# A change to a kernel

A Trainium2 kernel in raw Bass. Each change is traced through the code before it is run; then its result is given, and at the end why.

## The inputs

From the reference program:

~~~python
kernel_name = 'mk_decoder_postln_d1_seqx_r8_ba1f30'
~~~

The reference program's inputs, by name, type and shape:

~~~text
x: float32 [32, 64, 512]
ctx_4096: float32 [32, 64, 512]
L0_attn_q_codes: int32 [512, 4096]
L0_attn_q_scales: float32 [4, 4096]
L0_attn_k_codes: int32 [512, 1024]
L0_attn_k_scales: float32 [4, 1024]
L0_attn_v_codes: int32 [512, 1024]
L0_attn_v_scales: float32 [4, 1024]
L0_attn_o_codes: int32 [4096, 512]
L0_attn_o_scales: float32 [32, 512]
L0_ffn_Wg: float32 [1376, 512]
L0_ffn_Wu: float32 [1376, 512]
L0_ffn_Wd: float32 [512, 1376]
L0_ffn_ag: float32 [1376]
L0_ffn_au: float32 [1376]
L0_ffn_ad: float32 [512]
~~~

## The kernel

This version passes the check below. Parts that the changes do not touch are left out, as marked.

~~~python
import numpy as np
from contextlib import ExitStack
import concourse.bass as bass
from concourse import mybir
F32 = mybir.dt.float32
F16 = mybir.dt.float16
BF16 = mybir.dt.bfloat16
I32 = mybir.dt.int32
ALU = mybir.AluOpType
ACT = mybir.ActivationFunctionType
AX = mybir.AxisListType
P = 128
BATCH, SEQ, HID = 32, 64, 512
NH, NKV, HD = 32, 8, 128
REP = NH // NKV
TOK = BATCH * SEQ
TILES = TOK // P
KC = HID // P
QKV = (REP + 2) * HD
ROT = (REP + 1) * HD
GROUP_W = KC * QKV + REP * HID
CHUNK = 640
# ... lines 23 to 28 stand in the diff
FFN_W = 2 * KC * INTER + IC * HID
FCH = UNITS // STEP - TILES // STEP
WSCALE = 64.0
EPS = 1e-5
def in_range(n, lo, hi):
    return not isinstance(n, int) or lo <= n < hi
def last(end, step):
    return end - step + 1
def above(n, count):
    return not isinstance(n, int) or count > 0
def attention(nc, keep, x_nat, x_t, w_codes, w_scales, cos_d, sin_d, mask_d, ident_d, ffn_d):
    acc, xth, xtl, ffn_w, ident = keep["acc"], keep["xth"], keep["xtl"], keep["ffn_w"], keep["ident"]
    with ExitStack() as ctx:
        def sb(name, shape, dt):
            return ctx.enter_context(nc.sbuf_tensor(name, shape, dt))
        def pb(name, cols):
            return ctx.enter_context(nc.psum_tensor(name, [P, cols], F32))
        def sem(name):
            return ctx.enter_context(nc.semaphore(name))
        wh = sb("wh", [P, 2 * GROUP_W], F16)
        wl = sb("wl", [P, 2 * GROUP_W], F16)
        codes = sb("codes", [P, 2, CHUNK], I32)
# ... lines 51 to 57 stand in the diff
        mask = sb("mask", [P, REP * P], BF16)
        identb = sb("identb", [P, P], BF16)
# ... lines 60 to 77 left out
        ps_s = pb("ps_s", 512)
        ps_p = pb("ps_p", 512)
# ... lines 80 to 86 stand in the diff
        consts = sem("consts")
        xth_ready, xtl_ready = sem("xth_ready"), sem("xtl_ready")
        w32_ready, wh_ready, wl_ready = sem("w32_ready"), sem("wh_ready"), sem("wl_ready")
        ffn_ready = sem("ffn_ready")
# ... lines 91 to 99 left out
        acc_added = sem("acc_added")
# ... lines 101 to 106 left out
        def _(sp):
# ... lines 108 to 116 left out
            for dst, src in ((cos, cos_d), (sin, sin_d), (mask32, mask_d), (ident, ident_d)):
                sp.dma_start(dst[:], src).then_inc(const_in, 16)
            sp.dma_start(acc[:], x_nat.rearrange("t p f -> p t f")).then_inc(x_in, 16)
            with sp.Fori(2, last(NKV * NCHUNK, 2), 2) as c:
                load_chunk(c, 0)
# ... lines 122 to 131 stand in the diff
                        pool.wait_ge(ffn_ready, load_ffn)
                    pool.dma_start(ffn32[:], ffn_d[bass.ds(load_ffn, 1), :, :].rearrange("a p f -> p (a f)")
                                   ).then_inc(ffn_in, 16)
                if in_range(n, 1, UNITS + 1):
                    pool.wait_ge(inv_ready, n)
                    if above(n, n - 1):
                        pool.wait_ge(p_t, n - 1)
                    nc.gpsimd.tensor_tensor(
                        probn[:], prob[:],
                        inv[:, 1 - par, :].unsqueeze(2).to_broadcast([P, REP, P]),
                        ALU.mult).then_inc(prob_ready, 1)
                if in_range(n, 0, UNITS):
                    pool.wait_ge(rot_parts, 2 * n + 2)
                    if above(n, n):
                        pool.wait_ge(qk_t, n)
                    nc.gpsimd.tensor_tensor(rot[:], rot_c[:], rot_s[:], ALU.add).then_inc(rotated, 1)
# ... lines 148 to 154 stand in the diff
                body(n0, False)
            slot(UNITS, 0, None)
        @block.scalar
        def _(act):
            act.wait_ge(const_in, 64)
            nc.scalar.activation(identb[:], ident[:], ACT.Copy)
            nc.scalar.activation(mask[:].rearrange("p (h k) -> p h k", h=REP),
                                 mask32[:].unsqueeze(1).to_broadcast([P, REP, P]), ACT.Copy).then_inc(consts, 1)
            def chunk_high(c, buf):
# ... lines 164 to 175 stand in the diff
                    if above(n, n - 1):
                        act.wait_ge(prob_ready, n - 1)
# ... lines 178 to 195 left out
                if in_range(n, 1, UNITS + 1):
                    act.wait_ge(pv_done, n)
                    nc.scalar.activation(oth[:, 1 - par, :], ps_o[:], ACT.Copy).then_inc(oth_ready, 1)
# ... lines 199 to 212 stand in the diff
                body(n0, False)
            slot(UNITS, 0, None, 0)
        @block.vector
        def _(dve):
            def dequantise(c, buf):
                dve.wait_ge(chunk_in[buf], c // 2 * 32 + 32)
                if above(c, c - 1):
                    dve.wait_ge(wh_ready, c - 1)
                    dve.wait_ge(wl_ready, c - 1)
                nc.vector.scalar_tensor_tensor(w32[:, buf, :], codes[:, buf, :], -8.0, scales[:, buf, :],
                                               ALU.add, ALU.mult).then_inc(w32_ready, 1)
            def chunk_low(c, buf):
                dve.wait_ge(wh_ready, c + 1)
# ... lines 226 to 243 stand in the diff
                                            AX.X, ALU.max, negate=True).then_inc(max_ready, 1)
                if chunk is not None:
                    if above(n, n):
                        dve.wait_ge(qkv_done, n)
                    if above(n, n - 2):
                        dve.wait_ge(out_done, n - 2)
# ... lines 250 to 260 stand in the diff
                if in_range(n, 0, UNITS):
                    dve.wait_ge(qkv_done, n + 1)
                    if above(n, n):
                        dve.wait_ge(rotated, n)
                    nc.vector.tensor_tensor(rot_c[:], ps_qkv[:, 0:ROT], cos[:], ALU.mult).then_inc(rot_parts, 1)
                    src = ps_qkv[:, 0:ROT].rearrange("p (i two) -> p two i", two=2)
# ... lines 267 to 280 left out
                if in_range(n, 1, UNITS + 1):
                    dve.wait_ge(oth_ready, n)
                    nc.vector.tensor_tensor(otl[:, 1 - par, :], ps_o[:], oth[:, 1 - par, :],
                                            ALU.subtract).then_inc(otl_ready, 1)
                if in_range(n, 0, UNITS):
                    dve.wait_ge(qkh_ready, n + 1)
# ... lines 287 to 311 stand in the diff
                            xh = xth[:, k, bass.ds(xcol(n), P)]
                            xl = xtl[:, k, bass.ds(xcol(n), P)]
# ... lines 314 to 324 left out
                def project(h):
                    if not in_range(n, 2, UNITS + 2):
                        return
                    if h == 0:
                        pe.wait_ge(otl_ready, n - 1)
                        if above(n, n - 2):
                            pe.wait_ge(acc_added, n - 2)
                    w = bass.ds(wcol(n + 2 * TILES - 2, KC * QKV + h * HID), HID)
                    oh = oth[:, par, h * P:(h + 1) * P]
                    nc.tensor.matmul(ps_out[:], oh, wh[:, w], start=(h == 0), stop=False)
                    nc.tensor.matmul(ps_out[:], oh, wl[:, w], start=False, stop=False)
                    m = nc.tensor.matmul(ps_out[:], otl[:, par, h * P:(h + 1) * P], wh[:, w],
                                         start=False, stop=(h == REP - 1))
                    if h == REP - 1:
                        m.then_inc(out_done, 1)
# ... lines 340 to 360 left out
                if in_range(n, 0, UNITS):
# ... lines 362 to 374 left out
                                             stop=(h == REP - 1))
# ... lines 376 to 398 stand in the diff
        dve.wait_ge(sem_dve, n)
    v, root, r, a = (work[:, i, :] for i in range(4))
    step(nc.vector.reciprocal(r, root), count + 1)
    step(nc.vector.tensor_tensor(a, r, r, ALU.mult), count + 2)
    step(nc.vector.tensor_tensor(root, a, v, ALU.mult), count + 3)
    step(nc.vector.tensor_scalar(a, root, -0.5, 1.5, ALU.mult, ALU.add), count + 4)
    step(nc.vector.tensor_tensor(rstd[:], r, a, ALU.mult), count + 5)
    return count + 5
def normalise(nc, out, tile, meanvar, rstd, t):
    mean = meanvar[:, bass.ds(t, 1), 0:1].rearrange("p a f -> p (a f)")
    return nc.vector.tensor_scalar(out, tile, mean, rstd[:, bass.ds(t, 1)], ALU.subtract, ALU.mult)
def cross_attention(nc, keep, ctx_nat, ctx_t):
    acc, ident = keep["acc"], keep["ident"]
    SCALE = float(SEQ) ** -0.5
    VC = SEQ + 1
    FILLS = 7
    with ExitStack() as ctx:
        def sb(name, shape, dt):
            return ctx.enter_context(nc.sbuf_tensor(name, shape, dt))
        def pb(name, cols, dt=F32):
# ... lines 419 to 425 stand in the diff
        identh = sb("identh", [P, P], F16)
        ct32 = sb("ct32", [P, 2, TOK], F32)
        vth = sb("vth", [P, KC, BATCH, VC], F16)
        vtl = sb("vtl", [P, KC, BATCH, SEQ], F16)
        ctx32 = sb("ctx32", [P, 2, HID], F32)
        q_pair = sb("q_pair", [P, 4, HID], F16)
        k_pair = sb("k_pair", [P, 4, HID], F16)
        q_high = sb("q_high", [P, 4, HID], F16)
        k_low = sb("k_low", [P, 4, HID], F16)
# ... lines 435 to 446 left out
        stat = sem("stat1")
        root = sem("root1")
        ct_in = [sem("ct_in0"), sem("ct_in1")]
        vth_ready, vtl_ready = sem("vth_ready"), sem("vtl_ready")
# ... lines 451 to 454 left out
        high_ready, low_ready = sem("high_ready"), sem("low_ready")
# ... lines 456 to 458 left out
        pv_done, inv_ready, un_ready, un_t, x_added = (
            sem("pv_done1"), sem("inv_ready1"), sem("un_ready"), sem("un_t"), sem("x_added"))
        def mine(b):
            return slice(0, SEQ) if b % 2 == 0 else slice(SEQ, P)
        def other(b):
            return slice(SEQ, P) if b % 2 == 0 else slice(0, SEQ)
        block = ctx.enter_context(nc.Block())
        def run(eng, slot, first, end):
            for s in range(first, 4):
                slot(s, s % 4)
            with eng.Fori(4, last(BATCH - 4, 4), 4) as s0:
                for j in range(4):
                    slot(s0 + j, j)
            for s in range(BATCH - 4, end):
                slot(s, s % 4)
        @block.sync
        def _(sp):
            for k in range(KC):
                if k >= 2:
                    sp.wait_ge(vtl_ready, k - 1)
                sp.dma_start(ct32[:, k % 2, :], ctx_t[k, :, :]).then_inc(ct_in[k % 2], 16)
            def load(t, buf):
                if above(t, 2 * t - 2):
                    sp.wait_ge(low_ready, 2 * t - 2)
                sp.dma_start(ctx32[:, buf, :], ctx_nat[bass.ds(t, 1), :, :].rearrange("a p f -> p (a f)")
                             ).then_inc(ctx_in[buf], 16)
            load(0, 0)
            load(1, 1)
            with sp.Fori(2, last(TILES, 2), 2) as t:
                load(t, 0)
                load(t + 1, 1)
        @block.gpsimd
        def _(pool):
# ... lines 492 to 498 left out
            def slot(s, j):
                if in_range(s, 2, BATCH + 2):
                    for mc in range(KC):
                        pool.wait_ge(ph_ready, (s - 2) * KC + mc + 1)
                        nc.gpsimd.tensor_tensor(pl[:, j % 2, mc, :], e32[:, mc % 2, :], ph[:, j % 2, mc, :],
                                                ALU.subtract).then_inc(pl_ready, 1)
            run(pool, slot, 0, BATCH + 2)
# ... lines 506 to 536 stand in the diff
                        if above(c, c - 1):
                            act.wait_ge(pl_ready, c - 1)
                        nc.scalar.activation(e32[:, mc % 2, :], ps_e[mc % 2][:], ACT.Exp,
                                             scale=SCALE).then_inc(exp_ready, 1)
                        if mc == 0 and above(s, s - 3):
# ... lines 542 to 559 stand in the diff
            norm(0)
# ... lines 561 to 577 stand in the diff
                if in_range(s, 1, BATCH + 1):
                    dve.wait_ge(parts_t, s)
                    b1 = (j - 1) % 4
                    at = other(b1).start
# ... lines 582 to 584 left out
                for mc in range(KC):
                    if in_range(s, 0, BATCH):
# ... lines 587 to 594 stand in the diff
                        dve.wait_ge(parts_t, s - 1)
                    nc.vector.tensor_copy(negmax_parts[:, j % 2, :, 0], negmax[:, j % 2, :]).then_inc(parts_ready, 1)
                    dve.wait_ge(parts_ready, 2 * s + 1)
                    nc.vector.tensor_tensor(negmax_parts[:, j % 2, :, 1], negmax[:, j % 2, :],
                                            negmax_parts[:, j % 2, :, 0], ALU.subtract).then_inc(parts_ready, 1)
                if j % 2 == 1 and in_range(s, 5, BATCH + 5):
                    t = (s - 5) // 2
# ... lines 602 to 607 stand in the diff
                    v = ps_v[b3 % 2][:, 0:KC * VC].rearrange("p (n c) -> p n c", n=KC)
                    nc.vector.reciprocal(inv[:, b3 % 2, :], v[:, :, SEQ]).then_inc(inv_ready, 1)
                    dve.wait_ge(inv_ready, s - 2)
                    at = SEQ * (b3 % 2)
                    nc.vector.tensor_tensor(un[:, b3 // 2, :, at:at + SEQ], v[:, :, 0:SEQ],
                                            inv[:, b3 % 2, :].unsqueeze(2).to_broadcast([P, KC, SEQ]),
                                            ALU.mult).then_inc(un_ready, 1)
            run(dve, slot, 0, BATCH + 4)
        @block.tensor
        def _(pe):
            pe.wait_ge(fills, FILLS)
            pe.wait_ge(ident_ready, 1)
            def attend(s, j, n):
# ... lines 621 to 631 left out
                for mc in range(KC):
                    full, part = out[:, n * VC:(n + 1) * VC], out[:, n * VC:n * VC + SEQ]
                    high = vth[:, mc, bass.ds(s - 3, 1), :].rearrange("p a c -> p (a c)")
# ... lines 635 to 683 left out
                attend(s, j, 3)
# ... lines 685 to 692 stand in the diff
    with ExitStack() as ctx:
        def sb(name, shape, dt):
# ... lines 695 to 729 stand in the diff
                                 ).then_inc(small_in, 16)
# ... lines 731 to 752 stand in the diff
                    act.wait_ge(gu_done, u + 1)
                    nc.scalar.activation(gate[0:r, par, :], ps_g[par][0:r, :], ACT.Silu,
# ... lines 755 to 856 stand in the diff
        def sb(name, shape, dt):
            return ctx.enter_context(nc.sbuf_tensor(name, shape, dt))
        keep = {
            "acc": sb("acc", [P, TILES, HID], F32),
            "xth": sb("xth", [P, KC, TOK], F16),
# ... lines 862 to 867 stand in the diff
        feed_forward(nc, keep, ag_d, au_d, ad_d, out_d)
# ... lines 869 to 883 left out
    rows = o.reshape(NKV, REP, -1, HID).transpose(0, 2, 1, 3)
# ... lines 885 to 897 left out
def kernel(x, ctx_4096, L0_attn_q_codes, L0_attn_q_scales, L0_attn_k_codes, L0_attn_k_scales,
# ... lines 899 to 919 left out
    for name, v in host.items():
        v = np.ascontiguousarray(v)
        arrays[f"in_{name}"] = v
        args[name] = nc.dram_tensor(f"in_{name}", v.shape, mybir.dt.from_np(v.dtype), kind="ExternalInput").ap()
    args["out_d"] = nc.dram_tensor("out_0", (TILES, P, HID), F32, kind="ExternalOutput").ap()
# ... lines 925 to 927 left out
~~~

## The check

Each version is built for the chip and then run in the instruction-level simulator with its race detector on. The run must end, and the outputs must be finite and agree with the reference within bounds. A version can fail by a data race, a semaphore race, a deadlock, NaN or inf, wrong values, a read of memory that it has not written, or a refusal by the build. The simulator fills memory that was never written with NaN and refuses most reads of bytes that still belong to an earlier tile.

## Change 1, to the kernel above

~~~diff
--- before.py
+++ after.py
@@ -23,6 +23,7 @@
 NCHUNK = GROUP_W // CHUNK
 UNITS = NKV * TILES
 STEP = 4
+XB = STEP * P
 INTER = 1376
 IC = -(-INTER // P)
 ILAST = INTER - (IC - 1) * P
@@ -51,7 +52,7 @@
         scales = sb("scales", [P, 2, CHUNK], F32)
         w32 = sb("w32", [P, 2, CHUNK], F32)
         ffn32 = sb("ffn32", [P, CHUNK], F32)
-        xt32 = sb("xt32", [P, TOK], F32)
+        xt32 = sb("xt32", [P, 2, KC, XB], F32)
         cos = sb("cos", [P, ROT], F32)
         sin = sb("sin", [P, ROT], F32)
         mask32 = sb("mask32", [P, P], F32)
@@ -80,7 +81,7 @@
         ps_o = pb("ps_o", 512)
         ps_out = pb("ps_out", 512)
         const_in = sem("const_in")
-        xt_in = sem("xt_in")
+        xt_in = [sem("xt_in0"), sem("xt_in1")]
         x_in = sem("x_in")
         chunk_in = [sem("chunk_in0"), sem("chunk_in1")]
         ffn_in = sem("ffn_in")
@@ -122,10 +123,13 @@
                 load_chunk(c + 1, 1)
         @block.gpsimd
         def _(pool):
-            pool.dma_start(xt32[:], x_t[0, :, :]).then_inc(xt_in, 16)
-            for k in range(1, KC):
-                pool.wait_ge(xtl_ready, k)
-                pool.dma_start(xt32[:], x_t[k, :, :]).then_inc(xt_in, 16)
+            def load_x(i):
+                if i >= 2:
+                    pool.wait_ge(xtl_ready, i - 1)
+                pool.dma_start(xt32[:, i % 2], x_t[:, :, i * XB:(i + 1) * XB].rearrange("k p c -> p k c")
+                               ).then_inc(xt_in[i % 2], 16)
+            load_x(0)
+            load_x(1)
             def slot(n, par, load_ffn):
                 if load_ffn is not None:
                     if above(n, load_ffn):
@@ -148,7 +152,10 @@
             def body(n0, ffn):
                 for j in range(STEP):
                     slot(n0 + j, j % 2, n0 // STEP if ffn and j == 0 else None)
-            body(0, True)
+            for j in range(STEP):
+                slot(j, j % 2, 0 if j == 0 else None)
+                if j + 2 < TOK // XB:
+                    load_x(j + 2)
             with pool.Fori(STEP, last(UNITS - TILES, STEP), STEP) as n0:
                 body(n0, True)
             with pool.Fori(UNITS - TILES, last(UNITS, STEP), STEP) as n0:
@@ -164,12 +171,13 @@
                 act.wait_ge(w32_ready, c + 1)
                 nc.scalar.activation(wh[:, bass.ds(c % (2 * NCHUNK) * CHUNK, CHUNK)], w32[:, buf, :],
                                      ACT.Copy, scale=WSCALE).then_inc(wh_ready, 1)
+            def x_high(i):
+                act.wait_ge(xt_in[i % 2], 16 * (i // 2 + 1))
+                nc.scalar.activation(xth[:, :, i * XB:(i + 1) * XB], xt32[:, i % 2], ACT.Copy).then_inc(xth_ready, 1)
             for c in range(NCHUNK):
                 chunk_high(c, c % 2)
-                if c % 2 == 1:
-                    k = c // 2
-                    act.wait_ge(xt_in, 16 * (k + 1))
-                    nc.scalar.activation(xth[:, k, :], xt32[:], ACT.Copy).then_inc(xth_ready, 1)
+                if c == 0:
+                    x_high(0)
             def slot(n, par, chunk, buf):
                 if in_range(n, 1, UNITS + 1):
                     act.wait_ge(max_ready, n)
@@ -199,14 +207,16 @@
                 if in_range(n, 0, UNITS):
                     act.wait_ge(qk_t, n + 1)
                     nc.scalar.activation(qkh[:], ps_qk[:, 0:ROT], ACT.Copy).then_inc(qkh_ready, 1)
-            def body(n0, chunks):
+            def body(n0, chunks, x_blocks=0):
                 for j in range(STEP):
                     slot(n0 + j, j % 2, n0 // 2 + NCHUNK + j // 2 if chunks and j % 2 == 0 else None, j // 2)
+                    if j + 1 < x_blocks:
+                        x_high(j + 1)
                     if chunks and j == 3:
                         act.wait_ge(ffn_in, n0 // STEP * 16 + 16)
                         nc.scalar.activation(ffn_w[:, bass.ds(n0 // STEP * CHUNK, CHUNK)], ffn32[:],
                                              ACT.Copy).then_inc(ffn_ready, 1)
-            body(0, True)
+            body(0, True, TOK // XB)
             with act.Fori(STEP, last(UNITS - TILES, STEP), STEP) as n0:
                 body(n0, True)
             with act.Fori(UNITS - TILES, last(UNITS, STEP), STEP) as n0:
@@ -226,18 +236,19 @@
                 at = bass.ds(c % (2 * NCHUNK) * CHUNK, CHUNK)
                 nc.vector.scalar_tensor_tensor(wl[:, at], w32[:, buf, :], WSCALE, wh[:, at],
                                                ALU.mult, ALU.subtract).then_inc(wl_ready, 1)
+            def x_low(i):
+                dve.wait_ge(xth_ready, i + 1)
+                at = slice(i * XB, (i + 1) * XB)
+                nc.vector.tensor_tensor(xtl[:, :, at], xt32[:, i % 2], xth[:, :, at],
+                                        ALU.subtract).then_inc(xtl_ready, 1)
             dequantise(0, 0)
             for c in range(NCHUNK):
                 if c + 1 < NCHUNK:
                     dequantise(c + 1, (c + 1) % 2)
                 chunk_low(c, c % 2)
-                if c % 2 == 1:
-                    k = c // 2
-                    dve.wait_ge(xth_ready, k + 1)
-                    nc.vector.tensor_tensor(xtl[:, k, :], xt32[:], xth[:, k, :],
-                                            ALU.subtract).then_inc(xtl_ready, 1)
-            dve.wait_ge(x_in, 16)
-            def slot(n, par, chunk, buf):
+                if c == 0:
+                    x_low(0)
+            def slot(n, par, chunk, buf, final=False):
                 if in_range(n, 1, UNITS + 1):
                     dve.wait_ge(scores, n)
                     nc.vector.tensor_reduce(negmax[:, 1 - par, :], ps_s[:].rearrange("p (h k) -> p h k", h=REP),
@@ -250,11 +261,16 @@
                     dequantise(chunk, buf)
                 if in_range(n, 3, UNITS + 3):
                     dve.wait_ge(out_done, n - 2)
+                    if isinstance(n, int) and n == 3:
+                        dve.wait_ge(x_in, 16)
                     if above(n, n - 3):
                         dve.wait_ge(acc_added, n - 3)
                     tile = acc[:, bass.ds((n + 2 * TILES - 3) % TILES, 1), :].rearrange("p a f -> p (a f)")
                     nc.vector.scalar_tensor_tensor(tile, ps_out[:], 1.0 / WSCALE, tile,
                                                    ALU.mult, ALU.add).then_inc(acc_added, 1)
+                    if final:
+                        dve.wait_ge(acc_added, n - 2)
+                        tile_statistics(nc, acc, keep["stats"], (n + 2 * TILES - 3) % TILES)
                 if in_range(n, 1, UNITS + 1):
                     dve.wait_ge(exp_ready, n)
                     nc.vector.reciprocal(inv[:, 1 - par, :], sums[:, 1 - par, :]).then_inc(inv_ready, 1)
@@ -287,25 +303,33 @@
                     nc.vector.tensor_tensor(qkl[:], ps_qk[:, 0:ROT], qkh[:], ALU.subtract).then_inc(qkl_ready, 1)
             def body(n0, chunks):
                 for j in range(STEP):
-                    slot(n0 + j, j % 2, n0 // 2 + NCHUNK + j // 2 if chunks and j % 2 == 0 else None, j // 2)
-            body(0, True)
+                    slot(n0 + j, j % 2, n0 // 2 + NCHUNK + j // 2 if chunks and j % 2 == 0 else None, j // 2,
+                         not chunks)
+            for j in range(STEP):
+                slot(j, j % 2, NCHUNK + j // 2 if j % 2 == 0 else None, j // 2)
+                if j + 1 < TOK // XB:
+                    x_low(j + 1)
             with dve.Fori(STEP, last(UNITS - TILES, STEP), STEP) as n0:
                 body(n0, True)
             with dve.Fori(UNITS - TILES, last(UNITS, STEP), STEP) as n0:
                 body(n0, False)
             for n in range(UNITS, UNITS + 3):
-                slot(n, n % 2, None, 0)
+                slot(n, n % 2, None, 0, True)
         @block.tensor
         def _(pe):
             pe.wait_ge(consts, 1)
             def slot(n, par):
                 if in_range(n, 0, UNITS):
-                    pe.wait_ge(wl_ready, n // TILES * NCHUNK + NCHUNK)
-                    if isinstance(n, int) and n == 0:
-                        pe.wait_ge(xtl_ready, KC)
+                    first = isinstance(n, int) and n == 0
+                    if first:
+                        pe.wait_ge(xtl_ready, 1)
+                    if not first:
+                        pe.wait_ge(wl_ready, n // TILES * NCHUNK + NCHUNK)
                     if above(n, n):
                         pe.wait_ge(vl_ready, n)
                     for k in range(KC):
+                        if first:
+                            pe.wait_ge(wl_ready, -(-(k + 1) * QKV // CHUNK))
                         for w_at, width, ps_at in ((0, 512, 0), (512, QKV - 512, 512)):
                             at = bass.ds(wcol(n, k * QKV + w_at), width)
                             out = ps_qkv[:, ps_at:ps_at + width]
@@ -376,23 +400,22 @@
                     m.then_inc(scores, 1)
             for n in range(STEP):
                 slot(n, n % 2)
+            pe.wait_ge(xtl_ready, TOK // XB)
             with pe.Fori(STEP, last(UNITS, STEP), STEP) as n0:
                 for j in range(STEP):
                     slot(n0 + j, j % 2)
             for n in range(UNITS, UNITS + 2):
                 slot(n, n % 2)
-def norm_statistics(nc, dve, act_wait, acc, stats, meanvar, rstd, work, sem_dve, count):
-    with dve.Fori(0, TILES, 1) as t:
-        nc.vector.bn_stats(stats[:, bass.ds(t, 1), :].rearrange("p a f -> p (a f)"),
-                           acc[:, bass.ds(t, 1), :].rearrange("p a f -> p (a f)")).then_inc(sem_dve, 1)
-    count += TILES
-    dve.wait_ge(sem_dve, count)
-    for t in range(TILES):
+def tile_statistics(nc, acc, stats, t):
+    return nc.vector.bn_stats(stats[:, bass.ds(t, 1), :].rearrange("p a f -> p (a f)"),
+                              acc[:, bass.ds(t, 1), :].rearrange("p a f -> p (a f)"))
+def norm_variance(nc, dve, stats, meanvar, work, sem_dve, count):
+    n = work.shape[2]
+    for t in range(n):
         nc.vector.bn_aggr(meanvar[:, t, :], stats[:, t, :]).then_inc(sem_dve, 1)
-    count += TILES
-    dve.wait_ge(sem_dve, count)
+    dve.wait_ge(sem_dve, count + n)
     nc.vector.tensor_scalar(work[:, 0, :], meanvar[:, :, 1], EPS, None, ALU.add).then_inc(sem_dve, 1)
-    return count + 1
+    return count + n + 1
 def norm_rstd(nc, dve, rstd, work, sem_dve, count):
     def step(ins, n):
         ins.then_inc(sem_dve, 1)
@@ -419,7 +442,7 @@
             return ctx.enter_context(nc.psum_tensor(name, [P, cols], dt))
         def sem(name):
             return ctx.enter_context(nc.semaphore(name))
-        stats = sb("stats1", [P, TILES, 6], F32)
+        stats = keep["stats"]
         meanvar = sb("meanvar1", [P, TILES, 2], F32)
         work = sb("work1", [P, 4, TILES], F32)
         rstd = sb("rstd1", [P, TILES], F32)
@@ -506,31 +529,29 @@
         @block.scalar
         def _(act):
             nc.scalar.activation(identh[:], ident[:], ACT.Copy).then_inc(ident_ready, 1)
-            for k in range(KC):
-                act.wait_ge(ct_in[k % 2], 16 * (k // 2 + 1))
-                nc.scalar.activation(vth[:, k, :, 0:SEQ], ct32[:, k % 2, :].rearrange("p (b c) -> p b c", b=BATCH),
-                                     ACT.Copy).then_inc(vth_ready, 1)
-            act.wait_ge(stat, 2 * TILES + 1)
+            act.wait_ge(stat, TILES + 1)
             nc.scalar.activation(work[:, 1, :], work[:, 0, :], ACT.Sqrt).then_inc(root, 1)
             def prepare(b, j, part):
-                i = j % 4
                 if part == 0:
                     act.wait_ge(x1_ready, b // 2 + 1)
                     if above(b, KC * (b - 3)):
                         act.wait_ge(s_done, KC * (b - 3))
-                    nc.scalar.activation(q_pair[mine(j), i, :], acc[mine(j), bass.ds(b // 2, 1), :]
-                                         .rearrange("p a f -> p (a f)"), ACT.Copy)
-                    return
-                if part == 1:
+                    nc.scalar.activation(q_pair[mine(j), j, :], acc[mine(j), bass.ds(b // 2, 1), :]
+                                         .rearrange("p a f -> p (a f)"), ACT.Copy).then_inc(high_ready, 1)
+                else:
                     act.wait_ge(ctx_in[j // 2], b // 4 * 16 + 16)
-                half = mine(j) if part == 1 else other(j)
-                e = nc.scalar.activation(k_pair[half, i, :], ctx32[mine(j), j // 2, :], ACT.Copy)
-                if part == 2:
-                    e.then_inc(high_ready, 1)
-            for part in range(3):
-                prepare(0, 0, part)
+                    nc.scalar.activation(k_pair[mine(j), j, :], ctx32[mine(j), j // 2, :],
+                                         ACT.Copy).then_inc(high_ready, 1)
+            def ctx_high(k):
+                act.wait_ge(ct_in[k % 2], 16 * (k // 2 + 1))
+                nc.scalar.activation(vth[:, k, :, 0:SEQ], ct32[:, k % 2, :].rearrange("p (b c) -> p b c", b=BATCH),
+                                     ACT.Copy).then_inc(vth_ready, 1)
+            prepare(0, 0, 0)
+            prepare(0, 0, 1)
             def slot(s, j):
                 for mc in range(KC):
+                    if mc < 2 and in_range(s, 0, BATCH - 1):
+                        prepare(s + 1, (j + 1) % 4, mc)
                     if in_range(s, 2, BATCH + 2):
                         c = (s - 2) * KC + mc
                         act.wait_ge(s_done, c + 1)
@@ -542,18 +563,15 @@
                             act.wait_ge(pv_done, s - 3)
                         act.wait_ge(exp_ready, c + 1)
                         nc.scalar.activation(ph[:, j % 2, mc, :], e32[:, mc % 2, :], ACT.Copy).then_inc(ph_ready, 1)
-                    if mc < 3 and in_range(s, 0, BATCH - 1):
-                        prepare(s + 1, (j + 1) % 4, mc)
+                if isinstance(s, int) and s < 2:
+                    ctx_high(2 * s)
+                    ctx_high(2 * s + 1)
             run(act, slot, 0, BATCH + 2)
         @block.vector
         def _(dve):
-            norm_statistics(nc, dve, None, acc, stats, meanvar, rstd, work, stat, 0)
-            for k in range(KC):
-                dve.wait_ge(vth_ready, k + 1)
-                nc.vector.tensor_tensor(vtl[:, k, :, :], ct32[:, k % 2, :].rearrange("p (b c) -> p b c", b=BATCH),
-                                        vth[:, k, :, 0:SEQ], ALU.subtract).then_inc(vtl_ready, 1)
+            done = norm_variance(nc, dve, stats, meanvar, work, stat, 0)
             dve.wait_ge(root, 1)
-            norm_rstd(nc, dve, rstd, work, stat, 2 * TILES + 1)
+            norm_rstd(nc, dve, rstd, work, stat, done)
             def norm(t):
                 tile = acc[:, bass.ds(t, 1), :].rearrange("p a f -> p (a f)")
                 normalise(nc, tile, tile, meanvar, rstd, t).then_inc(x1_ready, 1)
@@ -561,17 +579,22 @@
             norm(1)
             dve.wait_ge(fills, FILLS)
             def prepare(b, j, part):
-                i = j % 4
                 if part == 0:
-                    dve.wait_ge(high_ready, b + 1)
+                    dve.wait_ge(high_ready, 2 * b + 1)
                     dve.wait_ge(x1_ready, b // 2 + 1)
-                    nc.vector.tensor_tensor(q_pair[other(j), i, :], acc[mine(j), bass.ds(b // 2, 1), :]
-                                            .rearrange("p a f -> p (a f)"), q_pair[mine(j), i, :], ALU.subtract)
+                    nc.vector.tensor_tensor(q_pair[other(j), j, :], acc[mine(j), bass.ds(b // 2, 1), :]
+                                            .rearrange("p a f -> p (a f)"), q_pair[mine(j), j, :], ALU.subtract)
                 elif part == 1:
-                    nc.vector.tensor_tensor(k_low[mine(j), i, :], ctx32[mine(j), j // 2, :],
-                                            k_pair[mine(j), i, :], ALU.subtract)
+                    nc.vector.tensor_copy(q_high[mine(j), j, :], q_pair[mine(j), j, :])
+                    dve.wait_ge(high_ready, 2 * b + 2)
+                    nc.vector.tensor_copy(k_pair[other(j), j, :], k_pair[mine(j), j, :])
                 else:
-                    nc.vector.tensor_copy(q_high[mine(j), i, :], q_pair[mine(j), i, :]).then_inc(low_ready, 1)
+                    nc.vector.tensor_tensor(k_low[mine(j), j, :], ctx32[mine(j), j // 2, :],
+                                            k_pair[mine(j), j, :], ALU.subtract).then_inc(low_ready, 1)
+            def ctx_low(k):
+                dve.wait_ge(vth_ready, k + 1)
+                nc.vector.tensor_tensor(vtl[:, k, :, :], ct32[:, k % 2, :].rearrange("p (b c) -> p b c", b=BATCH),
+                                        vth[:, k, :, 0:SEQ], ALU.subtract).then_inc(vtl_ready, 1)
             for part in range(3):
                 prepare(0, 0, part)
             def slot(s, j):
@@ -587,8 +610,11 @@
                         dve.wait_ge(smax_done, s * KC + mc + 1)
                         nc.vector.tensor_reduce(negmax[:, j % 2, mc:mc + 1], ps_s[mc % 2][:], AX.X, ALU.max,
                                                 negate=True).then_inc(max_ready, 1)
-                    if mc < 3 and in_range(s, 0, BATCH - 1):
-                        prepare(s + 1, (j + 1) % 4, mc)
+                    if mc > 0 and in_range(s, 0, BATCH - 1):
+                        prepare(s + 1, (j + 1) % 4, mc - 1)
+                if isinstance(s, int) and s < 2:
+                    ctx_low(2 * s)
+                    ctx_low(2 * s + 1)
                 if in_range(s, 0, BATCH):
                     dve.wait_ge(max_ready, KC * (s + 1))
                     if above(s, s - 1):
@@ -602,6 +628,8 @@
                     dve.wait_ge(un_t, t + 1)
                     tile = acc[:, bass.ds(t, 1), :].rearrange("p a f -> p (a f)")
                     nc.vector.tensor_tensor(tile, ps_x[:], tile, ALU.add).then_inc(x_added, 1)
+                    dve.wait_ge(x_added, t + 1)
+                    tile_statistics(nc, acc, stats, t)
                 if in_range(s, 3, BATCH + 3):
                     b3 = (j - 3) % 4
                     dve.wait_ge(pv_done, s - 2)
@@ -685,8 +713,10 @@
             run(pe, slot, 0, BATCH + 4)
 def feed_forward(nc, keep, ag_d, au_d, ad_d, out_d):
     acc, xth, xtl, ffn_w, ident = keep["acc"], keep["xth"], keep["xtl"], keep["ffn_w"], keep["ident"]
-    GROUPS = TOK // 512
-    GT = TILES // GROUPS
+    GT = 4
+    GROUPS = TILES // GT
+    GTOK = GT * P
+    T_AT = {3 + 2 * i: i for i in range(GT)}
     w_gate = ffn_w[:, 0:KC * INTER].rearrange("p (k i) -> p k i", k=KC)
     w_up = ffn_w[:, KC * INTER:2 * KC * INTER].rearrange("p (k i) -> p k i", k=KC)
     w_down = ffn_w[:, 2 * KC * INTER:FFN_W].rearrange("p (c h) -> p c h", c=IC)
@@ -695,35 +725,41 @@
             return ctx.enter_context(nc.sbuf_tensor(name, shape, dt))
         def sem(name):
             return ctx.enter_context(nc.semaphore(name))
-        stats = sb("stats2", [P, TILES, 6], F32)
+        stats = keep["stats"]
         meanvar = sb("meanvar2", [P, TILES, 2], F32)
         work = sb("work2", [P, 4, TILES], F32)
         rstd = sb("rstd2", [P, TILES], F32)
+        stats3 = sb("stats3", [P, GT, 6], F32)
+        meanvar3 = sb("meanvar3", [P, GT, 2], F32)
+        work3 = sb("work3", [P, 4, GT], F32)
+        rstd3 = sb("rstd3", [P, GT], F32)
         ag = sb("ag", [P, IC], F32)
         au = sb("au", [P, IC], F32)
         ad = sb("ad", [P, HID], F32)
-        gate = sb("gate", [P, 2, 512], F32)
-        h32 = sb("h32", [P, 2, 512], F32)
-        hh = sb("hh", [P, 2, 512], F16)
-        hl = sb("hl", [P, 2, 512], F16)
-        y = sb("y", [P, 2, HID], F32)
+        gate = sb("gate", [P, 2, GTOK], F32)
+        h32 = sb("h32", [P, 2, GTOK], F32)
+        hh = sb("hh", [P, 2, GTOK], F16)
+        hl = sb("hl", [P, 2, GTOK], F16)
+        y = sb("y", [P, GT, HID], F32)
         staged = sb("staged", [P, 2, HID], F32)
         banks = [ctx.enter_context(nc.psum_tensor(f"ps_c{i}", [P, 512], F32)) for i in range(8)]
-        ps_g, ps_u, ps_d = banks[0:2], banks[2:4], banks[4:8]
-        stat, root = sem("stat2"), sem("root2")
+        ps_g, ps_u, ps_t, ps_d = banks[0:2], banks[2], banks[3], banks[4:8]
+        stat, root, stat3, root3 = sem("stat2"), sem("root2"), sem("stat3"), sem("root3")
         small_in = sem("small_in")
         x2_ready, x2_t, x2h_ready, x2l_ready = sem("x2_ready"), sem("x2_t"), sem("x2h_ready"), sem("x2l_ready")
         gu_done, gate_ready, h32_ready, hh_ready, hl_ready = (
             sem("gu_done"), sem("gate_ready"), sem("h32_ready"), sem("hh_ready"), sem("hl_ready"))
-        down_done, y_ready, y_added = sem("down_done"), sem("y_ready"), sem("y_added")
+        down_done, y_ready, y_added, y_stats = sem("down_done"), sem("y_ready"), sem("y_added"), sem("y_stats")
         x3_ready, out_sent = sem("x3_ready"), sem("out_sent")
         block = ctx.enter_context(nc.Block())
         def rows(ic):
             return P if ic < IC - 1 else ILAST
+        def tile_of(t):
+            return acc[:, bass.ds(t, 1), :].rearrange("p a f -> p (a f)")
         @block.sync
         def _(sp):
-            for v, src in ((ag, ag_d), (au, au_d)):
-                with nc.allow_non_contiguous_dma("one column per chunk"):
+            with nc.allow_non_contiguous_dma("one column per chunk"):
+                for v, src in ((ag, ag_d), (au, au_d)):
                     sp.dma_start(v[:, 0:IC - 1], src[0:(IC - 1) * P].rearrange("(c p) -> p c", p=P)
                                  ).then_inc(small_in, 16)
                     sp.dma_start(v[0:ILAST, IC - 1:IC], src[(IC - 1) * P:INTER].rearrange("(p c) -> p c", c=1)
@@ -731,22 +767,21 @@
             sp.dma_start(ad[:], ad_d.rearrange("(a f) -> a f", a=1).to_broadcast([P, HID])).then_inc(small_in, 16)
             with sp.Fori(0, TILES, 1) as t:
                 sp.wait_ge(x3_ready, t + 1)
-                sp.dma_start(out_d[bass.ds(t, 1), :, :].rearrange("a p f -> p (a f)"),
-                             acc[:, bass.ds(t, 1), :].rearrange("p a f -> p (a f)")).then_inc(out_sent, 16)
+                sp.dma_start(out_d[bass.ds(t, 1), :, :].rearrange("a p f -> p (a f)"), tile_of(t)
+                             ).then_inc(out_sent, 16)
             sp.wait_ge(out_sent, 16 * TILES)
         @block.scalar
         def _(act):
-            act.wait_ge(stat, 2 * TILES + 1)
+            act.wait_ge(stat, TILES + 1)
             nc.scalar.activation(work[:, 1, :], work[:, 0, :], ACT.Sqrt).then_inc(root, 1)
-            def high(t, j):
+            def high(t):
                 act.wait_ge(x2_t, t + 1)
-                nc.scalar.activation(xth[:, :, bass.ds(t * P, P)], ps_g[j][:].rearrange("p (k c) -> p k c", k=KC),
+                nc.scalar.activation(xth[:, :, bass.ds(t * P, P)], ps_t[:].rearrange("p (k c) -> p k c", k=KC),
                                      ACT.Copy).then_inc(x2h_ready, 1)
-            with act.Fori(0, last(TILES, 2), 2) as t:
-                high(t, 0)
-                high(t + 1, 1)
-            act.wait_ge(small_in, 80)
-            with act.Fori(0, GROUPS, 1) as g:
+            def root_of(g):
+                act.wait_ge(stat3, 10 * g + GT + 1)
+                nc.scalar.activation(work3[:, 1, :], work3[:, 0, :], ACT.Sqrt).then_inc(root3, 1)
+            def group(g, finish, prepare):
                 for ic in range(IC):
                     r, par = rows(ic), ic % 2
                     u = g * IC + ic
@@ -755,102 +790,146 @@
                                          scale=ag[0:r, ic:ic + 1]).then_inc(gate_ready, 1)
                     act.wait_ge(h32_ready, u + 1)
                     nc.scalar.activation(hh[0:r, par, :], h32[0:r, par, :], ACT.Copy).then_inc(hh_ready, 1)
-            act.wait_ge(stat, 4 * TILES + 7)
-            nc.scalar.activation(work[:, 1, :], work[:, 0, :], ACT.Sqrt).then_inc(root, 1)
+                    if prepare and ic in T_AT:
+                        high((g + 1) * GT + T_AT[ic])
+                    if finish and ic == GT:
+                        root_of(g - 1)
+            for t in range(GT):
+                high(t)
+            act.wait_ge(small_in, 80)
+            group(0, False, True)
+            with act.Fori(1, GROUPS - 1, 1) as g:
+                group(g, True, True)
+            group(GROUPS - 1, True, False)
+            root_of(GROUPS - 1)
         @block.vector
         def _(dve):
-            n = norm_statistics(nc, dve, None, acc, stats, meanvar, rstd, work, stat, 0)
+            n = norm_variance(nc, dve, stats, meanvar, work, stat, 0)
             dve.wait_ge(root, 1)
-            n = norm_rstd(nc, dve, rstd, work, stat, n)
-            def norm(t):
-                tile = acc[:, bass.ds(t, 1), :].rearrange("p a f -> p (a f)")
-                return normalise(nc, tile, tile, meanvar, rstd, t)
-            def low(t, j):
+            norm_rstd(nc, dve, rstd, work, stat, n)
+            def norm(t, j):
                 if above(t, t - 1):
                     dve.wait_ge(x2_t, t - 1)
-                tile = acc[:, bass.ds(t, 1), :].rearrange("p a f -> p (a f)")
-                normalise(nc, staged[:, j, :], tile, meanvar, rstd, t)
-                norm(t).then_inc(x2_ready, 1)
+                normalise(nc, staged[:, j, :], tile_of(t), meanvar, rstd, t).then_inc(x2_ready, 1)
+                normalise(nc, tile_of(t), tile_of(t), meanvar, rstd, t)
+            def low(t):
                 dve.wait_ge(x2h_ready, t + 1)
-                nc.vector.tensor_tensor(xtl[:, :, bass.ds(t * P, P)], ps_g[j][:].rearrange("p (k c) -> p k c", k=KC),
+                nc.vector.tensor_tensor(xtl[:, :, bass.ds(t * P, P)], ps_t[:].rearrange("p (k c) -> p k c", k=KC),
                                         xth[:, :, bass.ds(t * P, P)], ALU.subtract).then_inc(x2l_ready, 1)
-            low(0, 0)
-            low(1, 1)
-            with dve.Fori(2, last(TILES, 2), 2) as t:
-                low(t, 0)
-                low(t + 1, 1)
-            dve.wait_ge(small_in, 80)
-            with dve.Fori(0, GROUPS, 1) as g:
+            def scaled(g):
+                dve.wait_ge(down_done, g + 1)
+                for tt in range(GT):
+                    nc.vector.tensor_tensor(y[:, tt, :], ps_d[tt][:], ad[:], ALU.mult).then_inc(y_ready, 1)
+            def added(g, tt):
+                t = g * GT + tt
+                dve.wait_ge(y_ready, t + 1)
+                nc.vector.tensor_tensor(tile_of(t), y[:, tt, :], tile_of(t), ALU.add).then_inc(y_added, 1)
+                dve.wait_ge(y_added, t + 1)
+                nc.vector.bn_stats(stats3[:, tt, :], tile_of(t)).then_inc(y_stats, 1)
+            def variance(g):
+                dve.wait_ge(y_stats, (g + 1) * GT)
+                norm_variance(nc, dve, stats3, meanvar3, work3, stat3, 10 * g)
+            def deviation(g):
+                dve.wait_ge(root3, g + 1)
+                norm_rstd(nc, dve, rstd3, work3, stat3, 10 * g + GT + 1)
+            def send(g, tt):
+                t = g * GT + tt
+                normalise(nc, tile_of(t), tile_of(t), meanvar3, rstd3, tt).then_inc(x3_ready, 1)
+            def group(g, finish, prepare):
+                if finish:
+                    scaled(g - 1)
                 for ic in range(IC):
                     r, par = rows(ic), ic % 2
                     u = g * IC + ic
                     dve.wait_ge(gate_ready, u + 1)
-                    nc.vector.scalar_tensor_tensor(h32[0:r, par, :], ps_u[par][0:r, :], au[0:r, ic:ic + 1],
+                    nc.vector.scalar_tensor_tensor(h32[0:r, par, :], ps_u[0:r, :], au[0:r, ic:ic + 1],
                                                    gate[0:r, par, :], ALU.mult, ALU.mult).then_inc(h32_ready, 1)
                     dve.wait_ge(hh_ready, u + 1)
                     nc.vector.tensor_tensor(hl[0:r, par, :], h32[0:r, par, :], hh[0:r, par, :],
                                             ALU.subtract).then_inc(hl_ready, 1)
-                dve.wait_ge(down_done, g + 1)
-                for tt in range(GT):
-                    t = g * GT + tt
-                    nc.vector.tensor_tensor(y[:, tt % 2, :], ps_d[tt][:], ad[:], ALU.mult).then_inc(y_ready, 1)
-                    dve.wait_ge(y_ready, t + 1)
-                    tile = acc[:, bass.ds(t, 1), :].rearrange("p a f -> p (a f)")
-                    nc.vector.tensor_tensor(tile, y[:, tt % 2, :], tile, ALU.add).then_inc(y_added, 1)
-            dve.wait_ge(y_added, TILES)
-            n = norm_statistics(nc, dve, None, acc, stats, meanvar, rstd, work, stat, n)
-            dve.wait_ge(root, 2)
-            n = norm_rstd(nc, dve, rstd, work, stat, n)
-            with dve.Fori(0, TILES, 1) as t:
-                norm(t).then_inc(x3_ready, 1)
+                    if prepare:
+                        if ic in T_AT:
+                            low((g + 1) * GT + T_AT[ic])
+                        if ic + 2 in T_AT:
+                            norm((g + 1) * GT + T_AT[ic + 2], T_AT[ic + 2] % 2)
+                    if finish:
+                        if ic < GT:
+                            added(g - 1, ic)
+                        if ic == GT - 1:
+                            variance(g - 1)
+                        if ic == GT + 1:
+                            deviation(g - 1)
+                        if GT + 2 <= ic < 2 * GT + 2:
+                            send(g - 1, ic - GT - 2)
+            norm(0, 0)
+            for t in range(1, GT):
+                norm(t, t % 2)
+                low(t - 1)
+            low(GT - 1)
+            dve.wait_ge(small_in, 80)
+            group(0, False, True)
+            with dve.Fori(1, GROUPS - 1, 1) as g:
+                group(g, True, True)
+            group(GROUPS - 1, True, False)
+            scaled(GROUPS - 1)
+            for tt in range(GT):
+                added(GROUPS - 1, tt)
+            variance(GROUPS - 1)
+            deviation(GROUPS - 1)
+            for tt in range(GT):
+                send(GROUPS - 1, tt)
         @block.tensor
         def _(pe):
             def transpose(t, j):
                 pe.wait_ge(x2_ready, t + 1)
-                if above(t, t - 1):
-                    pe.wait_ge(x2l_ready, t - 1)
+                if above(t, t):
+                    pe.wait_ge(x2l_ready, t)
                 for k in range(KC):
-                    m = nc.tensor.transpose(ps_g[j][:, k * P:(k + 1) * P],
-                                            staged[:, j, k * P:(k + 1) * P], ident[:])
+                    m = nc.tensor.transpose(ps_t[:, k * P:(k + 1) * P], staged[:, j, k * P:(k + 1) * P], ident[:])
                 m.then_inc(x2_t, 1)
-            transpose(0, 0)
-            transpose(1, 1)
-            with pe.Fori(2, last(TILES, 2), 2) as t:
-                transpose(t, 0)
-                transpose(t + 1, 1)
-            pe.wait_ge(x2l_ready, TILES)
             def down(g, ic):
                 r, par = rows(ic), ic % 2
                 pe.wait_ge(hl_ready, g * IC + ic + 1)
                 for tt in range(GT):
+                    if ic == 0 and above(g, GT * (g - 1) + tt + 1):
+                        pe.wait_ge(y_ready, GT * (g - 1) + tt + 1)
                     c = slice(tt * P, (tt + 1) * P)
                     nc.tensor.matmul(ps_d[tt][:], hh[0:r, par, c], w_down[0:r, ic, :], start=(ic == 0), stop=False)
                     m = nc.tensor.matmul(ps_d[tt][:], hl[0:r, par, c], w_down[0:r, ic, :], start=False,
                                          stop=(ic == IC - 1))
                 if ic == IC - 1:
                     m.then_inc(down_done, 1)
-            def group(g):
+            def project(g, ic, out, w):
+                r = rows(ic)
+                c = slice(ic * P, ic * P + r)
+                for k in range(KC):
+                    nc.tensor.matmul(out[0:r, :], w[:, k, c], xth[:, k, bass.ds(g * GTOK, GTOK)],
+                                     start=(k == 0), stop=False)
+                    m = nc.tensor.matmul(out[0:r, :], w[:, k, c], xtl[:, k, bass.ds(g * GTOK, GTOK)],
+                                         start=False, stop=(k == KC - 1))
+                return m
+            def group(g, prepare):
+                pe.wait_ge(x2l_ready, GT * (g + 1))
                 for ic in range(IC):
-                    r, par = rows(ic), ic % 2
-                    c = slice(ic * P, ic * P + r)
-                    free = g * IC + ic - 1 if ic >= 2 else g * IC
+                    u = g * IC + ic
+                    if prepare and ic in T_AT:
+                        transpose((g + 1) * GT + T_AT[ic], T_AT[ic] % 2)
+                    free = u - 1 if ic >= 2 else u - ic
                     if above(g, free):
-                        pe.wait_ge(h32_ready, free)
-                    for out, w in ((ps_g, w_gate), (ps_u, w_up)):
-                        for k in range(KC):
-                            nc.tensor.matmul(out[par][0:r, :], w[:, k, c], xth[:, k, bass.ds(g * 512, 512)],
-                                             start=(k == 0), stop=False)
-                            m = nc.tensor.matmul(out[par][0:r, :], w[:, k, c], xtl[:, k, bass.ds(g * 512, 512)],
-                                                 start=False, stop=(k == KC - 1))
-                    m.then_inc(gu_done, 1)
-                    if ic == 1 and above(g, GT * g):
-                        pe.wait_ge(y_added, GT * g)
+                        pe.wait_ge(gate_ready, free)
+                    project(g, ic, ps_g[ic % 2], w_gate)
+                    if above(g, u):
+                        pe.wait_ge(h32_ready, u)
+                    project(g, ic, ps_u, w_up).then_inc(gu_done, 1)
                     if ic >= 1:
                         down(g, ic - 1)
                 down(g, IC - 1)
-            group(0)
-            with pe.Fori(1, GROUPS, 1) as g:
-                group(g)
+            for t in range(GT):
+                transpose(t, t % 2)
+            group(0, True)
+            with pe.Fori(1, GROUPS - 1, 1) as g:
+                group(g, True)
+            group(GROUPS - 1, False)
 def decoder_layer(nc, x_nat, x_t, ctx_nat, ctx_t, w_codes, w_scales, ffn_d, ag_d, au_d, ad_d,
                   cos_d, sin_d, mask_d, ident_d, out_d):
     with ExitStack() as ctx:
@@ -862,6 +941,7 @@
             "xtl": sb("xtl", [P, KC, TOK], F16),
             "ffn_w": sb("ffn_w", [P, FCH * CHUNK], F16),
             "ident": sb("ident", [P, P], F32),
+            "stats": sb("stats", [P, TILES, 6], F32),
         }
         attention(nc, keep, x_nat, x_t, w_codes, w_scales, cos_d, sin_d, mask_d, ident_d, ffn_d)
         cross_attention(nc, keep, ctx_nat, ctx_t)
~~~

### Trace

1. Diff, in order.
- Constants: `XB = STEP * P` = 512.
- Attention buffers: `xt32` becomes `[P, 2, KC, XB]` F32, and `xt_in` becomes two semaphores.
- Attention pool: four token-block loads (`load_x`) replace four k-row loads. Blocks 2 and 3 move behind slots 0 and 1.
- Attention ACT/DVE: `x_high`/`x_low` work per block, block 0 after chunk 0, the others after slots 0..2. The `x_in` wait moves to n == 3. `final` adds `tile_statistics` into `keep["stats"]`.
- Attention PE: slot 0 waits `xtl_ready` 1 and a per-k `wl_ready`. `xtl_ready` 4 is awaited before the Fori.
- Norm helpers: `bn_stats` is split off, and `norm_variance` counts n+1.
- Cross-attention ACT/DVE: `stat` threshold is TILES+1. The `vth`/`vtl` work becomes `ctx_high`/`ctx_low` after the mc loop of slots 0 and 1. `prepare` is re-split, with two `high_ready` increments per batch.
- Feed-forward: rewritten pipeline with `ps_t`, `ps_u` as one bank, `stats3` and its relatives, `T_AT`, and `y` with 4 slots.
- `decoder_layer`: `stats` is added to keep.

2. Attention x blocks. TOK // XB = 4. `load_x(0)` puts 16 on `xt_in0` and `load_x(1)` puts 16 on `xt_in1`. `load_x(2)` waits `xtl_ready` 1, `load_x(3)` waits 2. `x_high(2)` waits `xt_in0` 32. Can two loads share a semaphore in flight? Load 2 waits for `x_low(0)`, which waited `xth_ready` 1, which followed 16 on `xt_in0`. That line closes it. The DRAM pattern "k p c -> p k c" keeps partitions in dim 0 of the SBUF side.

3. Does the interleave hang in attention? ACT `x_high(2)` follows its slot 1 and needs pool `load_x(2)`, which follows pool slot 0 and needs `xtl_ready` 1, raised during the chunk prologue. ACT `x_high(3)` needs `load_x(3)`, after pool slot 1, with `xtl_ready` 2 from DVE after its slot 0. DVE `x_low(3)` follows its slot 2, and PE asks for `xtl_ready` 4 only after its slot 3. No printed cycle.

4. PE slot 0: `-(-(k + 1) * QKV // CHUNK)` gives 2, 3, 4, 5 for k = 0..3. Columns end at 768, 1536, 2304, 3072, against chunk ends 1280, 1920, 2560, 3200. All are covered. Slots 1..3 wait for 8 chunks before `project` reads the output weights at slot 2. Slots 0..3 read tokens 0..511 if `xcol` is tile times P; that definition is left out.

5. Statistics. The final Fori covers n = 112..127. At n = 112..114 tiles 13..15 of unit group 6 get premature statistics. Does that survive? n = 128..130 are called with `final` True and rewrite tiles 13..15, after `dve.wait_ge(acc_added, n - 2)`. Tiles 0..12 come at n = 115..127. Values are final. `x_in` is awaited at n == 3, before the first `acc` access. The last `bn_stats` carries no increment, and the next reader sits in the following Block. The old phase likewise read `acc` at that boundary with no wait; what Block exit does is not printed.

6. Cross-attention counts. `norm_variance` adds 16 + 1 = 17, ACT waits `TILES + 1` = 17, and `norm_rstd` starts at `done` = 17. These agree. `high_ready` is 2b+1 after q and 2b+2 after k; DVE waits 2b+1, then 2b+2. `low_ready` is raised once per batch at the end of part 2. These agree too.

7. Cross-attention start, with the moved `vth` work. SP is untouched:
`for k in range(KC): if k >= 2: sp.wait_ge(vtl_ready, k - 1)`, then `sp.dma_start(ct32[:, k % 2, :], ...)`, and only afterwards `load(0, 0)`, the increment of `ctx_in[0]`. So the first `ctx32` load needs `vtl_ready` 1 (for k = 2) and 2 (for k = 3). Who raises `vtl_ready` now? Only `ctx_low(k)`, called after the mc loop of DVE `slot(0)` as `ctx_low(0)`, `ctx_low(1)`. It waits `vth_ready` k+1, raised only by ACT `ctx_high(k)`, at the end of ACT `slot(0)`.

8. Does ACT reach slot 0 without `ctx32`? ACT runs identh, waits `stat` 17, Sqrt, `prepare(0, 0, 0)` (waits `x1_ready` 1, met by DVE `norm(0)`), then `prepare(0, 0, 1)`: `act.wait_ge(ctx_in[j // 2], b // 4 * 16 + 16)` is `ctx_in[0]` >= 16. That call stands before `def slot` and before `run(act, ...)`.
- SP has issued k = 0 and k = 1, and stops at k = 2 with `vtl_ready` = 0.
- ACT stops with `ctx_in[0]` = 0, `high_ready` = 1.
- DVE does `prepare(0, 0, 0)` (`high_ready` 1 is met), then part 1 copies `q_high` and stops at `dve.wait_ge(high_ready, 2)`.

The chain is: SP waits `vtl_ready`, held by DVE `ctx_low(0)`. DVE waits `high_ready` 2, held by ACT. ACT waits `ctx_in[0]`, held by SP.

9. Could something else break the cycle? In the removed code, `act.wait_ge(ct_in[k % 2], ...)` and `dve.wait_ge(vth_ready, k + 1)` ran for all four k before either engine's `prepare(0, ...)`, so SP passed its two waits first. The loops moved past slot 0 while SP's queue order stayed. The left-out pool lines 492-498 stand before its slot definition. The only printed `.then_inc(ctx_in[buf], 16)` is in SP's `load`, and the only ones for `vtl_ready` and `vth_ready` are in `ctx_low` and `ctx_high`. Engine queues issue in program order, so no later `ctx_high` can pass the blocked wait. This hang holds on every schedule.

10. Feed-forward, briefly. `stat3` adds 4 + 1 + 5 = 10 per group, matching `10 * g`; ACT waits 10g+5. `T_AT` = {3:0, 5:1, 7:2, 9:3}; norms fall at ic 1, 3, 5, 7, two chunks ahead of each transpose. `ps_u` is rewritten only after `h32_ready` u, `ps_g` after `gate_ready` u-1 (u at ic 0). `ps_t` is rewritten after `x2l_ready` t. `ps_d[tt]` is restarted after `y_ready`. ACT asks for `stat3` at ic 4, after DVE's variance at ic 3. No fault found.

11. Space. `xt32` grows by 8192 bytes and keep by 384 in the attention phase. The printed tensors there come to 184448 bytes per partition of about 212992, but lines 60-77 are left out, so the total cannot be formed. A refusal stays a small possibility.

12. Ranking. The three-way wait of steps 7-9 is certain once cross-attention starts, and nothing printed before it fails. Only an unseen space overflow would come earlier. The forecast is that the kernel gets through attention and stops with SP, ACT and DVE waiting on each other.

Verdict before the run: it deadlocks (chance of passing: 3 in 100).

### Result

The version deadlocked.

~~~text
DeadlockException: Deadlock detected!
simulate(): machine quiescent with 45 timeline(s) still parked — deadlock:
  core 0 I-2331: parked on SemWait { wait: SyncWait { sync_type: semaphore, id: 140, ant_name: Some("vtl_ready"), wait_mode: sem_ge_imm, wait_value: Some(1), wait_reg: None }, receive_overhead_ns: 0 }
  core 0 I-2381: parked on SemWait { wait: SyncWait { sync_type: semaphore, id: 155, ant_name: Some("ph_ready"), wait_mode: sem_ge_imm, wait_value: Some(1), wait_reg: None }, receive_overhead_ns: 35 }
  core 0 I-2537: parked on SemWait { wait: SyncWait { sync_type: semaphore, id: 141, ant_name: Some("ctx_in0"), wait_mode: sem_ge_imm, wait_value: Some(16), wait_reg: None }, receive_overhead_ns: 8 }
[cut]
~~~

## Trying a fix

Steps 7 to 9 found this fault: `vtl_ready` 1 (I-2331) is SP's wait at k = 2, `ctx_in0` 16 (I-2537) is ACT's in `prepare(0, 0, 1)`, and Pool's `ph_ready` 1 is downstream. SP must issue both initial `ctx32` loads before waiting for `vtl_ready`.

~~~diff
--- before.py
+++ after.py
@@ -497,8 +497,4 @@
         @block.sync
         def _(sp):
-            for k in range(KC):
-                if k >= 2:
-                    sp.wait_ge(vtl_ready, k - 1)
-                sp.dma_start(ct32[:, k % 2, :], ctx_t[k, :, :]).then_inc(ct_in[k % 2], 16)
             def load(t, buf):
                 if above(t, 2 * t - 2):
@@ -508,4 +504,8 @@
             load(0, 0)
             load(1, 1)
+            for k in range(KC):
+                if k >= 2:
+                    sp.wait_ge(vtl_ready, k - 1)
+                sp.dma_start(ct32[:, k % 2, :], ctx_t[k, :, :]).then_inc(ct_in[k % 2], 16)
             with sp.Fori(2, last(TILES, 2), 2) as t:
                 load(t, 0)
~~~

`load(0, 0)` and `load(1, 1)` need no wait and feed batches 0 to 3. Slot 0 can then end and raise `vtl_ready` 1 and 2, which release k = 2 and 3 for slot 1. `load(2, 0)` is first needed in slot 3. No count or buffer changes. The remaining risk is a hidden fault: PE's left-out waits in cross-attention, or the feed-forward pipeline that has not yet run. A pass is likely. Chance of passing: 88 in 100.

The patched version passed the check.

The passing run confirms that the cycle is gone and that no second fault was behind it in the simulator; the patched version was not run on a chip. The patch cures the fault, adds no wait and keeps the moved work. "SP must issue both initial `ctx32` loads" is too strong: `load(0, 0)` alone feeds `prepare` for batches 0 and 1, so slot 0 could end. `load(1, 1)` is first needed in slot 1.

## Why change 1 failed

The rule comes from the code: a set of waits hangs when each wait's only increment lies behind another wait of the set. Before the change, ACT and DVE handled all four k before the first `prepare`, which made the same SP order safe. A chip would hang too (not run); the Trainium skill's "Debugging Trainium Hangs" names unsatisfiable semaphore waits as a cause.

The trace in hindsight. The forecast was right. Steps 7 to 9 decided it: the waits they give for SP and ACT are both in the message; DVE's place follows from the code. The recount holds: 16 + 1 = 17 for `stat`, 2, 3, 4, 5 chunks in slot 0, 10 `stat3` increments per group, 184448 bytes of printed attention tensors. Step 4 leaned on the left-out `xcol`, step 11 on left-out tensors, and step 5 left open what Block exit does. The first run settles that the build accepted the space; it does not test the feed-forward reasoning of step 10. The patched version ran through that phase and passed, which agrees with step 10.

To carry over. When work that raises a semaphore is moved later, look at what every engine that waits on that semaphore, a DMA-issuing one included, issues behind its wait, and check that nothing needed before the moved work is among it.
